# A change to a kernel

A Trainium2 kernel in Tile. Each change is traced through the code before it is run; then its result is given, and at the end why.

## The inputs

From the reference program:

~~~python
kernel_name = 'mk_prb_d1_jaxref_r8_c9dc63'
_drawn_inputs = setup_inputs
def setup_inputs(seed: int=0):
    np.random.seed(seed)
    _w = jnp.asarray
    def _L0_attn_setup():
        import jax, jax.numpy as jnp
        import numpy as np
        HEADS = 16
        SCALE = 8.0
        EPS = 1e-12
        def _l2norm(t):
            n = jnp.sqrt(jnp.sum(t * t, axis=-1, keepdims=True))
            return t / jnp.maximum(n, EPS)
        key = jax.random.key(seed)
        k0, k1, k2, k3, k4 = jax.random.split(key, 5)
        b, n, d = (1, 512, 128)
        w_scale = 1.0 / np.sqrt(d)
        return {'x': jax.random.normal(k0, (b, n, d), dtype=jnp.float32), 'Wq': jax.random.normal(k1, (d, d), dtype=jnp.float32) * w_scale, 'Wk': jax.random.normal(k2, (d, d), dtype=jnp.float32) * w_scale, 'Wv': jax.random.normal(k3, (d, d), dtype=jnp.float32) * w_scale, 'Wo': jax.random.normal(k4, (d, d), dtype=jnp.float32) * w_scale}
    _L0_attn_in = _L0_attn_setup()
    def _L0_ffn_setup():
        import jax, jax.numpy as jnp
        import numpy as np
        B, S, H, M, E, K = (4, 256, 128, 512, 8, 2)
        key = jax.random.key(seed)
        ks = jax.random.split(key, 6)
        x = jax.random.normal(ks[0], (B, S, H), dtype=jnp.float32)
        Wr = jax.random.normal(ks[1], (E, H), dtype=jnp.float32) * (1.0 / np.sqrt(H))
        W1 = jax.random.normal(ks[2], (E, M, H), dtype=jnp.float32) * np.sqrt(2.0 / (H + M))
        b1 = jax.random.normal(ks[3], (E, M), dtype=jnp.float32) * 1e-06
        W2 = jax.random.normal(ks[4], (E, H, M), dtype=jnp.float32) * np.sqrt(2.0 / (H + M))
        b2 = jax.random.normal(ks[5], (E, H), dtype=jnp.float32) * 1e-06
        return {'x': x, 'Wr': Wr, 'W1': W1, 'b1': b1, 'W2': W2, 'b2': b2}
    _L0_ffn_in = _L0_ffn_setup()
    _d = {'L0_attn_x': _L0_attn_in['x'], 'L0_attn_Wq': _L0_attn_in['Wq'], 'L0_attn_Wk': _L0_attn_in['Wk'], 'L0_attn_Wv': _L0_attn_in['Wv'], 'L0_attn_Wo': _L0_attn_in['Wo'], 'L0_ffn_Wr': _L0_ffn_in['Wr'], 'L0_ffn_W1': _L0_ffn_in['W1'], 'L0_ffn_b1': _L0_ffn_in['b1'], 'L0_ffn_W2': _L0_ffn_in['W2'], 'L0_ffn_b2': _L0_ffn_in['b2']}
    _x0 = _d['L0_attn_x']
    _d['L0_attn_x'] = jax.random.normal(jax.random.fold_in(jax.random.key(seed), 1), (16, 512, 128), dtype=_x0.dtype)
    del _x0
    return _d
def setup_inputs(seed=0):
    import zlib
    import numpy as np
    out = dict(_drawn_inputs(seed))
    spreads = {}
    factors = {}
    for name, (base, spread) in spreads.items():
        noise = np.random.default_rng([zlib.crc32(name.encode()), seed]).standard_normal(out[name].shape)
        drawn = base * np.exp(spread * noise) if base else spread * noise
        out[name] = jnp.asarray(drawn.astype(out[name].dtype))
    for name, factor in factors.items():
        out[name] = (out[name] * factor).astype(out[name].dtype)
    return out
~~~

## The kernel

This version passes the check below.

~~~python
from contextlib import ExitStack
import concourse.bass as bass
import concourse.tile as tile
from concourse import mybir
from concourse.bass import ts
from concourse.masks import make_identity
from concourse._compat import with_exitstack
F32 = mybir.dt.float32
I32 = mybir.dt.int32
AF = mybir.ActivationFunctionType
ALU = mybir.AluOpType
AX = mybir.AxisListType
PSUM = bass.MemoryType.PSUM
HEADS = 16
SCALE = 8.0
L2_EPS = 1e-12
LN_EPS = 1e-5
@with_exitstack
def attention_moe_kernel(
    ctx: ExitStack,
    tc: tile.TileContext,
    x: bass.AP,
    wq: bass.AP,
    wk: bass.AP,
    wv: bass.AP,
    wo: bass.AP,
    wrT: bass.AP,
    w1T: bass.AP,
    b1T: bass.AP,
    w2T: bass.AP,
    b2: bass.AP,
    out: bass.AP,
):
    nc = tc.nc
    B, S, D = x.shape
    E = wrT.shape[1]
    M = w1T.shape[2]
    P = 128
    NC = S // P
    NM = M // P
    DH = D // HEADS
    VW = 32
    NQKV = 3 * D
    NG = 4
    GB = 4
    LAG = 1
    T = B * S
    NT = B * NC
    BT = 2 * P
    NB = 2 * T // BT + E - 1
    NR = 3
    NFILL = -(-NB * BT // (P * NR))
    SLOTS = NFILL * P * NR
    ROW = D + 2
    FIRST = B - 3
    const = ctx.enter_context(tc.tile_pool(name="const", bufs=1))
    keep = ctx.enter_context(tc.tile_pool(name="keep", bufs=1))
    x_sb = []
    def load_x(b):
        t = keep.tile([P, NC, D], F32, tag=f"x{b}", name=f"x{b}")
        nc.sync.dma_start(t, x[b].rearrange("(c p) d -> p c d", p=P))
        x_sb.append(t)
    wall = const.tile([P, NQKV], F32, name="wall")
    wr_sb = const.tile([P, 32], F32, name="wr_sb")
    wo_sb = const.tile([P, D], F32, name="wo_sb")
    b1_sb = const.tile([P, E, NM], F32, name="b1_sb")
    nc.vector.memset(wr_sb, 0.0)
    nc.scalar.dma_start(wr_sb[:, :E], wrT)
    for n, w in enumerate((wq, wk, wv)):
        nc.scalar.dma_start(wall[:, n * D : (n + 1) * D], w)
    nc.scalar.dma_start(wo_sb, wo)
    nc.scalar.dma_start(b1_sb, b1T)
    for b in range(B):
        load_x(b)
    dram = ctx.enter_context(
        tc.tile_pool(name="dram", bufs=1, space=bass.MemoryType.DRAM)
    )
    slots = dram.tile([SLOTS, ROW], F32, name="slots")
    results = dram.tile([2 * T, D], F32, name="results")
    ident = const.tile([P, P], F32, name="ident")
    make_identity(nc, ident)
    hm4 = const.tile([P, NG, P // (NG * DH)], F32, name="hm4")
    nc.gpsimd.memset(hm4, 1.0)
    for sign, base in ((1, 0), (-1, DH - 1)):
        nc.gpsimd.affine_select(
            out=hm4,
            in_=hm4,
            compare_op=ALU.is_ge,
            fill=0.0,
            base=base,
            pattern=[[-sign * DH, NG], [-sign * NG * DH, P // (NG * DH)]],
            channel_multiplier=sign,
        )
    hmask = const.tile([P, NG], F32, name="hmask")
    nc.vector.tensor_reduce(hmask, hm4, AX.X, ALU.add)
    tri = const.tile([P, E, E], F32, name="tri")
    nc.gpsimd.memset(tri, 1.0)
    nc.gpsimd.affine_select(
        out=tri,
        in_=tri,
        compare_op=ALU.is_gt,
        fill=0.0,
        base=0,
        pattern=[[1, E], [-1, E]],
        channel_multiplier=0,
    )
    xnT = [keep.tile([P, S], F32, tag=f"xnT{b}", name=f"xnT{b}") for b in range(B)]
    wsel = keep.tile([P, 2, NT], F32, name="wsel")
    pos = keep.tile([P, 2, NT], I32, name="pos")
    bexp = keep.tile([P, NB], F32, name="bexp")
    bexp_i = keep.tile([P, NB], I32, name="bexp_i")
    bias1 = keep.tile([P, NB, NM], F32, name="bias1")
    mv = keep.tile([P, NT, 2], F32, name="mv")
    rstd = keep.tile([P, NT], F32, name="rstd")
    with ExitStack() as actx:
        actx.enter_context(
            tc.manual_schedule(engines={mybir.EngineType.PE, mybir.EngineType.SP})
        )
        pool = lambda name, bufs, **kw: actx.enter_context(
            tc.tile_pool(name=name, bufs=bufs, **kw)
        )
        p2 = pool("p2", 2)
        sm = pool("sm", 2)
        exp_p = pool("exp_p", 5)
        ps_sim = pool("ps_sim", 3, space=PSUM)
        ps_av = pool("ps_av", 1, space=PSUM)
        ps_m = pool("ps_m", 1, space=PSUM)
        def misc(name):
            return ps_m.tile([P, 512], F32, tag="misc", name=name)
        def stats(b0):
            for b in range(b0, b0 + GB):
                st = sm.tile([P, NC, 6], F32, tag="st", name=f"st{b}")
                for c in range(NC):
                    nc.vector.bn_stats(st[:, c], x_sb[b][:, c])
                    nc.vector.bn_aggr(mv[:, b * NC + c], st[:, c])
            cols = slice(b0 * NC, (b0 + GB) * NC)
            sd = sm.tile([P, GB * NC], F32, tag="sd", name=f"sd{b0}")
            nc.vector.tensor_scalar_add(sd, mv[:, cols, 1], LN_EPS)
            nc.scalar.activation(sd, sd, AF.Sqrt)
            nc.vector.reciprocal(rstd[:, cols], sd)
        vaugs = [
            p2.tile([P, NC, HEADS, VW], F32, tag=f"vaug{n}", name=f"vaug{n}", bufs=1)
            for n in range(2)
        ]
        def normalise(b):
            if b % GB == 0:
                stats(b)
            for c in range(NC):
                i = b * NC + c
                nc.gpsimd.tensor_scalar(
                    rows[:, i, :D], x_sb[b][:, c], mv[:, i, 0:1], rstd[:, i : i + 1],
                    ALU.subtract, ALU.mult,
                )
            half = ps_sim.tile([P, 2, S], F32, tag="sim", name=f"xnt{b}")
            for c in range(NC):
                nc.tensor.transpose(half[:, 0, ts(c, P)], rows[:, b * NC + c, :D], ident)
            nc.scalar.copy(xnT[b], half[:, 0])
        def route(b0):
            n = GB * NC
            cols = slice(b0 * NC, b0 * NC + n)
            lt = misc(f"lt{b0}")
            for g in range(GB):
                nc.tensor.matmul(
                    lt[32 * g : 32 * g + 32], wr_sb, xnT[b0 + g], start=True, stop=True
                )
            ltT = p2.tile([P, S], F32, tag="oa", name=f"ltT{b0}")
            nc.vector.tensor_copy(ltT, lt)
            half = ps_sim.tile([P, 2, S], F32, tag="sim", name=f"lg{b0}")
            for c in range(NC):
                nc.tensor.transpose(half[:, 0, ts(c, P)], ltT[:, ts(c, P)], ident)
            three = [P, n, E]
            def new(name, shape=three):
                return rs.tile(shape, F32, tag=name, name=f"{name}{b0}")
            lg, val, pr = new("lg"), new("val"), new("pr")
            nc.vector.tensor_copy(
                lg.rearrange("p (g c) e -> p c g e", g=GB),
                half[:, 0].rearrange("p (c g w) -> p c g w", g=GB, w=32)[:, :, :, :E],
            )
            wide = lambda t: t.unsqueeze(2).to_broadcast(three)
            tops, seen = [], lg
            for k in range(2):
                mx, at = new(f"mx{k}", [P, n]), new(f"at{k}", [P, n])
                sel = sels[k][:, cols]
                nc.vector.tensor_reduce(mx, seen, AX.X, ALU.max)
                nc.vector.tensor_tensor(val, seen, wide(mx), ALU.is_equal)
                nc.vector.tensor_mul(val, val, back_e.unsqueeze(1).to_broadcast(three))
                nc.vector.tensor_reduce(at, val, AX.X, ALU.max)
                nc.vector.tensor_tensor(sel, val, wide(at), ALU.is_equal)
                if not k:
                    nc.vector.tensor_scalar(
                        rows[:, cols, D + 1], at, -1.0, float(E), ALU.mult, ALU.add
                    )
                    rest = new("rest")
                    nc.vector.scalar_tensor_tensor(
                        rest, sel, -3.0e38, lg, ALU.mult, ALU.add
                    )
                    seen = rest
                tops.append(mx)
            nc.vector.tensor_sub(pr, lg, wide(tops[0]))
            nc.scalar.activation(pr, pr, AF.Exp)
            two = new("two", [P, 2, n])
            for k in range(2):
                nc.vector.tensor_sub(two[:, k], tops[k], tops[0])
            nc.scalar.activation(two, two, AF.Exp)
            sums = new("sums", [P, n])
            nc.vector.tensor_reduce(sums, pr, AX.X, ALU.add)
            nc.vector.reciprocal(sums, sums)
            nc.vector.tensor_mul(
                two, two, sums.unsqueeze(1).to_broadcast([P, 2, n])
            )
            nc.vector.tensor_add(sums, two[:, 0], two[:, 1])
            nc.vector.reciprocal(sums, sums)
            nc.vector.tensor_mul(
                wsel[:, :, cols], two, sums.unsqueeze(1).to_broadcast([P, 2, n])
            )
        def place():
            def wide(name, n=NT):
                t = exp_p.tile([P, 2, S], F32, tag="ex", name=name)
                return t.rearrange("p a s -> p (a s)")[:, : n * E].rearrange(
                    "p (n e) -> p n e", e=E
                )
            both = wide("both")
            nc.vector.tensor_add(both, sels[0], sels[1])
            half = ps_sim.tile([P, 2, S], F32, tag="sim", name="before")
            before, count = half[:, 0].rearrange("p (n e) -> p n e", e=E), half[:, 1]
            for e in range(E):
                nc.tensor.matmul(
                    count[:NT, e : e + 1], both[:, :, e], ones[:, 0:1],
                    start=True, stop=True,
                )
            cnt = rs.tile([NT, E], F32, tag="cnt", name="cnt")
            nc.vector.tensor_copy(cnt, count[:NT, :E])
            early = wide("early")[:NT]
            nc.vector.tensor_mul(
                early,
                cnt.unsqueeze(1).to_broadcast([NT, NT, E]),
                upper[:NT, :NT].unsqueeze(2).to_broadcast([NT, NT, E]),
            )
            nc.tensor.matmul(before, upper, both, start=True, stop=False)
            nc.tensor.matmul(before, ones[:NT], early, start=False, stop=True)
            total = misc("total")
            nc.tensor.matmul(total[:, :E], ones[:NT], cnt, start=True, stop=True)
            many = T // BT
            more = rs.tile([P, E, many], F32, tag="more", name="more")
            nblk = rs.tile([P, E], F32, tag="nblk", name="nblk")
            start = rs.tile([P, E], F32, tag="start", name="start")
            end = rs.tile([P, E], F32, tag="end", name="end")
            tot = rs.tile([P, E], F32, tag="tot", name="tot")
            nc.vector.tensor_copy(tot, total[:, :E])
            nc.vector.tensor_tensor(
                more,
                tot.unsqueeze(2).to_broadcast([P, E, many]),
                steps_bt.unsqueeze(1).to_broadcast([P, E, many]),
                ALU.is_gt,
            )
            nc.vector.tensor_reduce(nblk, more, AX.X, ALU.add)
            sq = rs.tile([P, E, E], F32, tag="sq", name="sq")
            nc.vector.tensor_mul(
                sq, tri, nblk.unsqueeze(1).to_broadcast([P, E, E])
            )
            nc.vector.tensor_reduce(start, sq, AX.X, ALU.add)
            nc.vector.tensor_add(end, start, nblk)
            nc.vector.tensor_single_scalar(start, start, float(BT), ALU.mult)
            slot = wide("slot")
            nc.vector.tensor_add(
                slot, before, start.unsqueeze(1).to_broadcast([P, NT, E])
            )
            for k in range(2):
                mine = wide(f"mine{k}")
                at = rs.tile([P, NT], F32, tag="slot_k", name=f"slot_k{k}")
                nc.vector.tensor_mul(mine, slot, sels[k])
                nc.vector.tensor_reduce(at, mine, AX.X, ALU.add)
                nc.vector.tensor_copy(pos[:, k], at)
            past = wide("past", NB)
            nc.vector.tensor_tensor(
                past,
                iota_b.unsqueeze(2).to_broadcast([P, NB, E]),
                end.unsqueeze(1).to_broadcast([P, NB, E]),
                ALU.is_ge,
            )
            nc.vector.tensor_reduce(bexp, past, AX.X, ALU.add)
            nc.vector.tensor_scalar_min(bexp, bexp, float(E - 1))
            nc.vector.tensor_copy(bexp_i, bexp)
            nc.vector.tensor_tensor(
                past,
                bexp.unsqueeze(2).to_broadcast([P, NB, E]),
                iota_b[:, :E].unsqueeze(1).to_broadcast([P, NB, E]),
                ALU.is_equal,
            )
            for m in range(NM):
                part_m = wide(f"part_m{m}", NB)
                nc.vector.tensor_mul(
                    part_m, past, b1_sb[:, :, m].unsqueeze(1).to_broadcast([P, NB, E])
                )
                nc.vector.tensor_reduce(bias1[:, :, m], part_m, AX.X, ALU.add)
        sent = []
        def send(k, i):
            sent.append(nc.gpsimd.indirect_dma_start(
                slots[:, :],
                bass.IndirectOffsetOnAxis(ap=pos[:, k, i : i + 1], axis=0),
                rows[:, i],
                None,
            ))
            apart(sent[-1], "sent")
        def apart(ins, group):
            tc.declare_no_dep(ins.ins, group=group, reason="rows of their own")
            tc.add_to_no_dep_group(group, ins.ins)
        live = {}
        def prep(b):
            st = live[b] = {}
            qkv = p2.tile([P, NC, NQKV], F32, tag="qkv", name=f"qkv{b}")
            vaug = vaugs[b % 2]
            qkn = p2.tile([P, NC, 2 * D], F32, tag="qkn", name=f"qkn{b}")
            qT = p2.tile([P, S], F32, tag="qT", name=f"qT{b}")
            kT = p2.tile([P, NG, S], F32, tag="kT", name=f"kT{b}")
            st.update(vaug=vaug, qT=qT, kT=kT)
            def proj(c):
                pp = misc(f"proj{b}_{c}")
                nc.tensor.matmul(
                    pp[:, :NQKV], xnT[b][:, ts(c, P)], wall, start=True, stop=True
                )
                nc.scalar.copy(qkv[:, c], pp[:, :NQKV])
            def l2norm():
                nc.gpsimd.tensor_copy(
                    vaug[:, :, :, 0:DH],
                    qkv[:, :, 2 * D : 3 * D].rearrange("p c (h d) -> p c h d", d=DH),
                )
                nc.gpsimd.tensor_mul(qkn, qkv[:, :, : 2 * D], qkv[:, :, : 2 * D])
                ss = sm.tile([P, NC, 2 * HEADS], F32, tag="ss", name=f"ss{b}")
                nc.vector.tensor_reduce(
                    ss, qkn.rearrange("p c (h d) -> p c h d", d=DH), AX.X, ALU.add
                )
                nc.vector.tensor_scalar_max(ss, ss, L2_EPS * L2_EPS)
                nc.scalar.activation(ss, ss, AF.Sqrt)
                rn = sm.tile([P, NC, 2 * HEADS], F32, tag="rn", name=f"rn{b}")
                nc.vector.reciprocal(rn, ss)
                nc.vector.tensor_mul(
                    qkn.rearrange("p c (h d) -> p c h d", d=DH),
                    qkv[:, :, : 2 * D].rearrange("p c (h d) -> p c h d", d=DH),
                    rn.unsqueeze(3).to_broadcast([P, NC, 2 * HEADS, DH]),
                )
            def tq():
                pt = misc(f"qt{b}")
                for c in range(NC):
                    nc.tensor.transpose(pt[:, ts(c, P)], qkn[:, c, :D], ident)
                nc.vector.tensor_copy(qT, pt)
            def tk():
                pt = misc(f"kt{b}")
                for c in range(NC):
                    nc.tensor.transpose(pt[:, ts(c, P)], qkn[:, c, D:], ident)
                nc.vector.tensor_copy(kT[:, NG - 1], pt)
                for r in range(NG):
                    nc.vector.tensor_scalar_mul(
                        kT[:, r], kT[:, NG - 1], hmask[:, r : r + 1]
                    )
            return [lambda c=c: proj(c) for c in range(NC)] + [
                l2norm, gap, gap, gap, gap, tq, tk,
            ]
        def gap():
            pass
        def part(b, r, av):
            oa = p2.tile([P, S], F32, tag="oa", name=f"oa{b}_{r}")
            nc.vector.tensor_copy(oa, av)
            def back():
                pt = misc(f"back{b}_{r}")
                for c in range(NC):
                    nc.tensor.transpose(pt[:, ts(c, P)], oa[:, ts(c, P)], ident)
                sums = pt.rearrange("p (a v) -> p a v", v=VW)
                den = sm.tile([P, NC * NG], F32, tag="den", name=f"den{b}_{r}")
                nc.vector.reciprocal(den, sums[:, :, DH])
                o = live[b]["o"].rearrange("p c (g r d) -> p (c g) r d", r=NG, d=DH)
                nc.vector.tensor_mul(
                    o[:, :, r],
                    sums[:, :, 0:DH],
                    den.unsqueeze(2).to_broadcast([P, NC * NG, DH]),
                )
            return [gap, back]
        def finish(b):
            st = live[b]
            oT = p2.tile([P, S], F32, tag="oT", name=f"oT{b}")
            def to():
                pt = misc(f"ot{b}")
                for c in range(NC):
                    nc.tensor.transpose(pt[:, ts(c, P)], st["o"][:, c], ident)
                nc.scalar.copy(oT, pt)
            def wout():
                po = misc(f"po{b}")
                for c in range(NC):
                    nc.tensor.matmul(
                        po[:, ts(c, P)], oT[:, ts(c, P)], wo_sb, start=True, stop=True
                    )
                xb = x_sb[b].rearrange("p c d -> p (c d)")
                nc.vector.tensor_add(xb, po, xb)
                del live[b]
            return [gap, to, gap, wout] + ([lambda: combine(b)] if b >= FIRST else [])
        stages = (((0, 0),), ((1, 0), (3, (NC - 1) * P)), ((2, 0),))
        def scores(b, r, stage):
            st = live[b]
            blocks = stages[stage]
            width = sum((NC - j) * P for j, _ in blocks)
            halves = [
                ps_sim.tile([P, 2, S], F32, tag="sim", name=f"sim{b}_{r}_{stage}_{n}")
                for n in range(2)
            ]
            for j, col in blocks:
                for g in range(NG):
                    rows = slice(32 * g, 32 * g + 32)
                    nc.tensor.matmul(
                        halves[g // 2][:, g % 2, col : col + (NC - j) * P],
                        st["kT"][rows, r, ts(j, P)],
                        st["qT"][rows, j * P :],
                        start=True,
                        stop=True,
                    )
            exps = []
            for n, half in enumerate(halves):
                ex = exp_p.tile([P, 2, S], F32, tag="ex", name=f"ex{b}_{r}_{stage}_{n}")
                nc.scalar.activation(
                    ex[:, :, :width], half[:, :, :width], AF.Exp, scale=SCALE
                )
                for _, col in blocks:
                    diag = ex[:, :, col : col + P]
                    nc.gpsimd.affine_select(
                        out=diag,
                        in_=diag,
                        compare_op=ALU.is_ge,
                        fill=0.0,
                        base=0,
                        pattern=[[0, 2], [1, P]],
                        channel_multiplier=-1,
                    )
                exps.append(ex)
            return exps
        def weigh(b, r, stage, ex, av):
            vaug = live[b]["vaug"]
            for j, col in stages[stage]:
                for g in range(NG):
                    nc.tensor.matmul(
                        av[32 * g : 32 * g + VW, j * P :],
                        vaug[:, j, NG * g + r],
                        ex[g // 2][:, g % 2, col : col + (NC - j) * P],
                        start=(j == 0),
                        stop=(j == 2),
                    )
        rctx = ExitStack()
        rs = rctx.enter_context(tc.tile_pool(name="rs", bufs=1))
        rows = rs.tile([P, NT, ROW], F32, name="rows")
        sels = [
            rs.tile([P, NT, E], F32, tag=f"sel{k}", name=f"sel{k}") for k in range(2)
        ]
        ones = rs.tile([P, P], F32, name="ones")
        nc.gpsimd.memset(ones, 1.0)
        upper = rs.tile([P, P], F32, name="upper")
        nc.gpsimd.affine_select(
            out=upper, in_=ones, compare_op=ALU.is_gt, fill=0.0, base=0,
            pattern=[[1, P]], channel_multiplier=-1,
        )
        count_up = rs.tile([P, NB], I32, name="count_up")
        iota_b = rs.tile([P, NB], F32, name="iota_b")
        steps_bt = rs.tile([P, T // BT], F32, name="steps_bt")
        back_e = rs.tile([P, E], F32, name="back_e")
        fill = rs.tile([P, NR, ROW], F32, name="fill")
        def counting(out, n, first, step, per_partition):
            nc.gpsimd.iota(
                count_up[:, :n], pattern=[[step, n]], base=first,
                channel_multiplier=per_partition,
            )
            nc.vector.tensor_copy(out, count_up[:, :n])
        nc.gpsimd.memset(fill, 0.0)
        nc.gpsimd.memset(fill[:, :, D : D + 1], float(2 * T))
        for k in range(NFILL):
            nc.scalar.dma_start(
                slots[k * P * NR : (k + 1) * P * NR].rearrange("(p r) w -> p r w", r=NR),
                fill,
            )
        counting(rows[:, :, D], NT, 0, 2 * P, 2)
        counting(iota_b, NB, 0, 1, 0)
        counting(steps_bt, T // BT, 0, BT, 0)
        counting(back_e, E, E, -1, 0)
        for t in vaugs:
            nc.gpsimd.memset(t, 0.0)
            nc.gpsimd.memset(t[:, :, :, DH : DH + 1], 1.0)
        for b in range(B):
            normalise(b)
            if b % GB == GB - 1:
                route(b - GB + 1)
        place()
        sends = [lambda k=k, i=i: send(k, i) for i in range(NT) for k in range(2)]
        for step in prep(0):
            step()
        pending = []
        ends, steps = [], []
        def go():
            if sends:
                sends.pop(0)()
            step = ends.pop(0) if ends else gap
            if step is gap and steps:
                step = steps.pop(0)
            step()
        def weigh_pending():
            b, r, stage, ex, av = pending.pop(0)
            weigh(b, r, stage, ex, av)
            if stage == len(stages) - 1:
                ends.extend(part(b, r, av) + (finish(b) if r == NG - 1 else []))
        def open_experts():
            for name, bufs in (("w_p", 3), ("g_p", 2), ("y_p", 3)):
                ep[name] = actx.enter_context(tc.tile_pool(name=name, bufs=bufs))
        ep = {}
        def fetch(i):
            e = nc.sync.value_load(bexp_i[0:1, i : i + 1], min_val=0, max_val=E - 1)
            xg = ep["w_p"].tile([P, 2, ROW], F32, tag="xg", name=f"xg{i}")
            w1 = ep["w_p"].tile([P, M], F32, tag="w1", name=f"w1_{i}")
            w2 = ep["w_p"].tile([P, NM, D], F32, tag="w2", name=f"w2_{i}")
            bb = ep["w_p"].tile([P, D], F32, tag="bb", name=f"bb{i}")
            nc.sync.dma_start(
                xg, slots[i * BT : (i + 1) * BT].rearrange("(c p) w -> p c w", p=P)
            )
            nc.sync.dma_start(w1, w1T[:, bass.ds(e, 1)].rearrange("p a m -> p (a m)"))
            nc.sync.dma_start(
                w2, w2T[:, bass.ds(e, 1)].rearrange("p a m d -> p (a m) d")
            )
            nc.sync.dma_start(bb, b2[bass.ds(e, 1)].to_broadcast([P, D]))
            return xg, w1, w2, bb
        def turn(i, got):
            xg = got[0]
            pt = misc(f"xgt{i}")
            for c in range(2):
                nc.tensor.transpose(pt[:, ts(c, P)], xg[:, c, :D], ident)
            xgT = ep["g_p"].tile([P, BT], F32, tag="xgT", name=f"xgT{i}")
            nc.vector.tensor_copy(xgT, pt[:, :BT])
            return xgT
        def hidden(i, got, xgT):
            half = ps_sim.tile([P, 2, S], F32, tag="sim", name=f"ph{i}")
            ph = half.rearrange("p a (b s) -> p (a b) s", s=BT)
            gT = ep["g_p"].tile([P, NM, BT], F32, tag="gT", name=f"gT{i}")
            for m in range(NM):
                nc.tensor.matmul(
                    ph[:, m], got[1][:, ts(m, P)], xgT, start=True, stop=True
                )
                nc.scalar.activation(
                    gT[:, m], ph[:, m], AF.Gelu, bias=bias1[:, i, m : m + 1]
                )
            return gT
        def mix(i, got, gT):
            xg, _, w2, bb = got
            to = ep["y_p"].tile([P, 2], I32, tag="to", name=f"to{i}")
            nc.vector.scalar_tensor_tensor(
                to, xg[:, :, D + 1], bexp[:, i : i + 1], xg[:, :, D],
                ALU.not_equal, ALU.add,
            )
            av = ps_av.tile([P, S], F32, tag="av", name=f"py{i}")
            py = av.rearrange("p (c d) -> p c d", d=D)
            for c in range(2):
                for m in range(NM):
                    nc.tensor.matmul(
                        py[:, c], gT[:, m, ts(c, P)], w2[:, m],
                        start=(m == 0), stop=(m == NM - 1),
                    )
            y = ep["y_p"].tile([P, 2, D], F32, tag="y", name=f"y{i}")
            nc.vector.tensor_add(
                y, py[:, :2], bb.unsqueeze(1).to_broadcast([P, 2, D])
            )
            for c in range(2):
                apart(
                    nc.gpsimd.indirect_dma_start(
                        results[:, :],
                        bass.IndirectOffsetOnAxis(ap=to[:, c : c + 1], axis=0),
                        y[:, c],
                        None,
                        bounds_check=2 * T - 1,
                        oob_is_err=False,
                    ),
                    "results",
                )
        def experts():
            got = {0: fetch(0)}
            xgT = {0: turn(0, got[0])}
            ahead = None
            for i in range(NB):
                if i + 1 < NB:
                    got[i + 1] = fetch(i + 1)
                gT = hidden(i, got[i], xgT.pop(i))
                if i + 1 < NB:
                    xgT[i + 1] = turn(i + 1, got[i + 1])
                if ahead is not None:
                    mix(*ahead)
                ahead = (i, got.pop(i), gT)
            mix(*ahead)
        back_in = {}
        def bring(b):
            yt = ep["g_p"].tile([P, NC, 2, D], F32, tag="yt", name=f"yt{b}")
            nc.sync.dma_start(
                yt,
                results[2 * S * b : 2 * S * (b + 1)].rearrange(
                    "(c p k) d -> p c k d", p=P, k=2
                ),
            )
            back_in[b] = yt
        def combine(b):
            if not back_in:
                bring(b)
            if b + 1 < B:
                bring(b + 1)
            yt = back_in.pop(b)
            for c in range(NC):
                i = b * NC + c
                for k in range(2):
                    nc.vector.scalar_tensor_tensor(
                        x_sb[b][:, c], yt[:, c, k], wsel[:, k, i : i + 1], x_sb[b][:, c],
                        ALU.mult, ALU.add,
                    )
            nc.sync.dma_start(out[b].rearrange("(c p) d -> p c d", p=P), x_sb[b])
        def flush():
            while pending:
                weigh_pending()
            while ends or steps:
                go()
        for b in range(B):
            if b + 1 < B:
                steps += prep(b + 1)
            if b == FIRST:
                flush()
                while sends:
                    go()
                rctx.close()
                open_experts()
                experts()
                late = [lambda n=n: combine(n) for n in range(FIRST)]
            live[b]["o"] = p2.tile([P, NC, D], F32, tag="o", name=f"o{b}")
            for r in range(NG):
                av = None
                for stage in range(len(stages)):
                    if stage == 0:
                        av = ps_av.tile([P, S], F32, tag="av", name=f"av{b}_{r}")
                    ex = scores(b, r, stage)
                    go()
                    pending.append((b, r, stage, ex, av))
                    if len(pending) > LAG:
                        weigh_pending()
                    go()
                    if b >= FIRST and late:
                        late.pop(0)()
            while steps:
                go()
        flush()
        while late:
            late.pop(0)()
def kernel(**inputs):
    import numpy as np
    import concourse.bacc as bacc
    from concourse.bass_utils import run_bass_kernel_spmd
    P = 128
    w1 = np.asarray(inputs["L0_ffn_W1"])
    w2 = np.asarray(inputs["L0_ffn_W2"])
    b1 = np.asarray(inputs["L0_ffn_b1"])
    E, M, D = w1.shape
    laid_out = {
        "x": inputs["L0_attn_x"],
        "wq": inputs["L0_attn_Wq"],
        "wk": inputs["L0_attn_Wk"],
        "wv": inputs["L0_attn_Wv"],
        "wo": inputs["L0_attn_Wo"],
        "wrT": np.asarray(inputs["L0_ffn_Wr"]).T,
        "w1T": w1.transpose(2, 0, 1),
        "b1T": b1.reshape(E, M // P, P).transpose(2, 0, 1),
        "w2T": w2.reshape(E, D, M // P, P).transpose(3, 0, 2, 1),
        "b2": inputs["L0_ffn_b2"],
    }
    nc = bacc.Bacc("TRN2", target_bir_lowering=False, num_devices=1)
    arrays, args = {}, []
    for name, a in laid_out.items():
        a = np.ascontiguousarray(a)
        arrays[f"in_{name}_dram"] = a
        args.append(
            nc.dram_tensor(
                f"in_{name}_dram", a.shape, mybir.dt.from_np(a.dtype), kind="ExternalInput"
            ).ap()
        )
    shape = np.asarray(inputs["L0_attn_x"]).shape
    args.append(nc.dram_tensor("out_0_dram", shape, F32, kind="ExternalOutput").ap())
    with tile.TileContext(nc) as tc:
        attention_moe_kernel(tc, *args)
    r = run_bass_kernel_spmd(nc, [arrays], core_ids=[0])
    return r.results[0]["out_0_dram"]
~~~

## The check

Each version is built for the chip and then run in the instruction-level simulator with its race detector on. The run must end, and the outputs must be finite and agree with the reference within bounds. A version can fail by a data race, a semaphore race, a deadlock, NaN or inf, wrong values, a read of memory that it has not written, or a refusal by the build. The simulator fills memory that was never written with NaN and refuses most reads of bytes that still belong to an earlier tile. Tile gives a tile its slot at its first write; tiles of one tag take their slots in the order in which the code first writes them, while other ready work may be reordered; a deadlock over slots is found when the kernel is built.

## Change 1, to the kernel above

~~~diff
--- before.py
+++ after.py
@@ -112,6 +112,7 @@
     bias1 = keep.tile([P, NB, NM], F32, name="bias1")
     mv = keep.tile([P, NT, 2], F32, name="mv")
     rstd = keep.tile([P, NT], F32, name="rstd")
+    shift = keep.tile([P, NT], F32, name="shift")
     with ExitStack() as actx:
         actx.enter_context(
             tc.manual_schedule(engines={mybir.EngineType.PE, mybir.EngineType.SP})
@@ -138,43 +139,46 @@
             nc.vector.tensor_scalar_add(sd, mv[:, cols, 1], LN_EPS)
             nc.scalar.activation(sd, sd, AF.Sqrt)
             nc.vector.reciprocal(rstd[:, cols], sd)
+            nc.vector.scalar_tensor_tensor(
+                shift[:, cols], mv[:, cols, 0], -1.0, rstd[:, cols], ALU.mult, ALU.mult
+            )
         vaugs = [
             p2.tile([P, NC, HEADS, VW], F32, tag=f"vaug{n}", name=f"vaug{n}", bufs=1)
             for n in range(2)
         ]
         def normalise(b):
-            if b % GB == 0:
-                stats(b)
             for c in range(NC):
                 i = b * NC + c
-                nc.gpsimd.tensor_scalar(
-                    rows[:, i, :D], x_sb[b][:, c], mv[:, i, 0:1], rstd[:, i : i + 1],
-                    ALU.subtract, ALU.mult,
-                )
-            half = ps_sim.tile([P, 2, S], F32, tag="sim", name=f"xnt{b}")
+                nc.scalar.activation(
+                    rows[:, i, :D], x_sb[b][:, c], AF.Identity,
+                    bias=shift[:, i : i + 1], scale=rstd[:, i : i + 1],
+                )
+            pt = misc(f"xnt{b}")
             for c in range(NC):
-                nc.tensor.transpose(half[:, 0, ts(c, P)], rows[:, b * NC + c, :D], ident)
-            nc.scalar.copy(xnT[b], half[:, 0])
-        def route(b0):
-            n = GB * NC
-            cols = slice(b0 * NC, b0 * NC + n)
+                nc.tensor.transpose(pt[:, ts(c, P)], rows[:, b * NC + c, :D], ident)
+            nc.scalar.copy(xnT[b], pt)
+        def logits(b0):
             lt = misc(f"lt{b0}")
             for g in range(GB):
                 nc.tensor.matmul(
                     lt[32 * g : 32 * g + 32], wr_sb, xnT[b0 + g], start=True, stop=True
                 )
-            ltT = p2.tile([P, S], F32, tag="oa", name=f"ltT{b0}")
-            nc.vector.tensor_copy(ltT, lt)
-            half = ps_sim.tile([P, 2, S], F32, tag="sim", name=f"lg{b0}")
+            ltT[b0] = p2.tile([P, S], F32, tag="oa", name=f"ltT{b0}")
+            nc.vector.tensor_copy(ltT[b0], lt)
+        ltT = {}
+        def route(b0):
+            n = GB * NC
+            cols = slice(b0 * NC, b0 * NC + n)
+            pt = misc(f"lg{b0}")
             for c in range(NC):
-                nc.tensor.transpose(half[:, 0, ts(c, P)], ltT[:, ts(c, P)], ident)
+                nc.tensor.transpose(pt[:, ts(c, P)], ltT[b0][:, ts(c, P)], ident)
             three = [P, n, E]
             def new(name, shape=three):
                 return rs.tile(shape, F32, tag=name, name=f"{name}{b0}")
             lg, val, pr = new("lg"), new("val"), new("pr")
             nc.vector.tensor_copy(
                 lg.rearrange("p (g c) e -> p c g e", g=GB),
-                half[:, 0].rearrange("p (c g w) -> p c g w", g=GB, w=32)[:, :, :, :E],
+                pt.rearrange("p (c g w) -> p c g w", g=GB, w=32)[:, :, :, :E],
             )
             wide = lambda t: t.unsqueeze(2).to_broadcast(three)
             tops, seen = [], lg
@@ -293,15 +297,16 @@
                     part_m, past, b1_sb[:, :, m].unsqueeze(1).to_broadcast([P, NB, E])
                 )
                 nc.vector.tensor_reduce(bias1[:, :, m], part_m, AX.X, ALU.add)
-        sent = []
+        selects, sends = [], []
         def send(k, i):
-            sent.append(nc.gpsimd.indirect_dma_start(
-                slots[:, :],
-                bass.IndirectOffsetOnAxis(ap=pos[:, k, i : i + 1], axis=0),
-                rows[:, i],
-                None,
-            ))
-            apart(sent[-1], "sent")
+            with tc.issue_after(selects[-1].ins):
+                dma = nc.gpsimd.indirect_dma_start(
+                    slots[:, :],
+                    bass.IndirectOffsetOnAxis(ap=pos[:, k, i : i + 1], axis=0),
+                    rows[:, i],
+                    None,
+                )
+            apart(dma, "sent")
         def apart(ins, group):
             tc.declare_no_dep(ins.ins, group=group, reason="rows of their own")
             tc.add_to_no_dep_group(group, ins.ins)
@@ -420,7 +425,7 @@
                 )
                 for _, col in blocks:
                     diag = ex[:, :, col : col + P]
-                    nc.gpsimd.affine_select(
+                    selects.append(nc.gpsimd.affine_select(
                         out=diag,
                         in_=diag,
                         compare_op=ALU.is_ge,
@@ -428,7 +433,7 @@
                         base=0,
                         pattern=[[0, 2], [1, P]],
                         channel_multiplier=-1,
-                    )
+                    ))
                 exps.append(ex)
             return exps
         def weigh(b, r, stage, ex, av):
@@ -469,7 +474,7 @@
         nc.gpsimd.memset(fill, 0.0)
         nc.gpsimd.memset(fill[:, :, D : D + 1], float(2 * T))
         for k in range(NFILL):
-            nc.scalar.dma_start(
+            nc.sync.dma_start(
                 slots[k * P * NR : (k + 1) * P * NR].rearrange("(p r) w -> p r w", r=NR),
                 fill,
             )
@@ -480,19 +485,27 @@
         for t in vaugs:
             nc.gpsimd.memset(t, 0.0)
             nc.gpsimd.memset(t[:, :, :, DH : DH + 1], 1.0)
-        for b in range(B):
-            normalise(b)
-            if b % GB == GB - 1:
-                route(b - GB + 1)
-        place()
-        sends = [lambda k=k, i=i: send(k, i) for i in range(NT) for k in range(2)]
+        stats(0)
+        normalise(0)
         for step in prep(0):
             step()
+        normalise(1)
+        for b in range(GB, B, GB):
+            stats(b)
+        router = []
+        for b in range(B):
+            if b > 1:
+                router.append(lambda b=b: normalise(b))
+            if b % GB == GB - 1:
+                router.append(lambda b=b - GB + 1: logits(b))
+                router.append(lambda b=b - GB + 1: route(b))
+        router.append(place)
+        router.append(lambda: sends.extend(
+            lambda k=k, i=i: send(k, i) for i in range(NT) for k in range(2)
+        ))
         pending = []
         ends, steps = [], []
         def go():
-            if sends:
-                sends.pop(0)()
             step = ends.pop(0) if ends else gap
             if step is gap and steps:
                 step = steps.pop(0)
@@ -503,7 +516,7 @@
             if stage == len(stages) - 1:
                 ends.extend(part(b, r, av) + (finish(b) if r == NG - 1 else []))
         def open_experts():
-            for name, bufs in (("w_p", 3), ("g_p", 2), ("y_p", 3)):
+            for name, bufs in (("w_p", 3), ("g_p", 2), ("y_p", 6)):
                 ep[name] = actx.enter_context(tc.tile_pool(name=name, bufs=bufs))
         ep = {}
         def fetch(i):
@@ -537,6 +550,7 @@
                 nc.tensor.matmul(
                     ph[:, m], got[1][:, ts(m, P)], xgT, start=True, stop=True
                 )
+            for m in range(NM):
                 nc.scalar.activation(
                     gT[:, m], ph[:, m], AF.Gelu, bias=bias1[:, i, m : m + 1]
                 )
@@ -580,6 +594,9 @@
                 if i + 1 < NB:
                     got[i + 1] = fetch(i + 1)
                 gT = hidden(i, got[i], xgT.pop(i))
+                if pending:
+                    weigh_pending()
+                go()
                 if i + 1 < NB:
                     xgT[i + 1] = turn(i + 1, got[i + 1])
                 if ahead is not None:
@@ -619,9 +636,8 @@
             if b + 1 < B:
                 steps += prep(b + 1)
             if b == FIRST:
-                flush()
                 while sends:
-                    go()
+                    sends.pop(0)()
                 rctx.close()
                 open_experts()
                 experts()
@@ -634,6 +650,10 @@
                         av = ps_av.tile([P, S], F32, tag="av", name=f"av{b}_{r}")
                     ex = scores(b, r, stage)
                     go()
+                    if router:
+                        router.pop(0)()
+                    if sends:
+                        sends.pop(0)()
                     pending.append((b, r, stage, ex, av))
                     if len(pending) > LAG:
                         weigh_pending()
~~~

### Trace

1. Hunks, in order.
 - `shift` [P,64] joins `keep`; `stats` fills it.
 - `normalise` drops its `stats` call, computes rows with a ScalarE Identity, and transposes into `misc` instead of a `sim` half.
 - `route` is split into `logits` (`misc`, tag `oa`) and `route` (`misc`).
 - `send` gains `issue_after(selects[-1].ins)`; `selects` collects the masks.
 - The `slots` fills go from ScalarE's queue to SP's.
 - The prologue keeps `stats`, normalise(0), prep(0) and normalise(1); the rest goes to `router`, one item per stage.
 - `go` no longer sends; the loop pops one send per stage.
 - `y_p` has 6 bufs; `hidden` does four matmuls, then four Gelus.
 - `experts` weighs pending work and calls `go`; `flush()` before it is gone.

2. Constants: B=16, S=512, NC=4, NT=64, T=8192, BT=256, NB=64+7=71, FIRST=13. Each b runs 4×3=12 stages.

3. Is the arithmetic the same? `shift = (mean * -1) * rstd`, and ACTIVATE gives `scale*x + bias = (x-mean)*rstd`. Both pointer operands are [P,1] fp32 in SBUF, which the Trainium skill's ScalarE page allows. `mv[:, cols, 0]` is written by `bn_aggr`, and `rstd[:, cols]` by the reciprocal, both before the new instruction. Columns 0..15 come from stats(0), the others from stats(4), stats(8) and stats(12), all emitted before the loop. The operands are legal and written.

4. Router order: iterations 0,1 normalise(2),(3); 2,3 logits(0), route(0); 4-7 normalise(4..7); 8,9 logits and route; 10-13 normalise(8..11); 14,15; 16-19 normalise(12..15); 20,21; 22 `place`; 23 the lambda that fills `sends`. Does each prep find its `xnT`? prep(1) runs in b=0 and normalise(1) is in the prologue. prep(2) is queued at iteration 12, after normalise(2) at 0. prep(15) comes far later. Each normalise reads `x_sb[b]` before `wout(b)` overwrites it: wout(0) comes after iteration 12, wout(1) after 24, and normalise(15) is at 19. Ordered.

5. Are 128 sends issued? Iteration 23 extends the list and sends one at once; 23 to 155 gives 133 chances. The list is empty before `rctx.close()`, and the `while sends` loop covers any rest. `selects[-1]` exists from iteration 0 and is earlier in the trace than the send, so the added edge makes no cycle. The `sent` group waives edges only among sends; the fills are outside it, so fill before send, and send before fetch, stay tracked. The fills on SP wait for `fill`'s memsets on GpSimd, which wait for nothing on SP.

6. Tag `oa` has 2 slots. `ltT` lives from logits to route, for example iterations 2 to 3, 8 to 9, 14 to 15 and 20 to 21. Each logits falls on stage 2. A part's `oa` is written in stage 0's `weigh_pending`, and `back` reads it in stage 1's first `go`. So at logits no part's `oa` is outstanding in the code, and route at stage 0 is popped before that stage's weigh. Two slots suffice.

7. `misc` has one slot. Each new user fills it and copies it out inside one call: normalise to `xnT`, logits to `ltT`, route to `lg`, place to `tot`. No second misc tile is opened between fill and copy. The four 32-partition matmuls of logits are single start/stop groups in separate quadrants. In route the view `(c g w)` is 4·4·32=512 columns, matching.

8. `place` now runs with attention in flight. Are five `ex` slots enough? At iteration 22 (b=1, r=3, stage 1), the pending pair of iteration 21 and the current pair hold four. `both` takes the fifth. `early` is written before the PE matmul that reads it, and the weigh that frees the pending pair follows that matmul in the fixed PE order. Does `early` starve? PE's order is the count matmuls, `matmul(before, upper, both, start=True, stop=False)`, then the matmul on `early`. The first two kinds do not need `early`, and they are `both`'s last readers. `cnt` needs only the count matmuls. So `both` is freed and `early` can take its slot from the free pool. A fixed rotation would instead make `early` wait for iteration 21's first tile and lock up; the allocator is described as a free pool, so this closes.

9. The rest of `place`: `slot` takes the slot of `early`. `mine0` then finds four ex tiles plus `slot`, and waits for the pending pair. PE's next work is `total`, which needs `misc` and `cnt`, then weigh of iteration 21; neither needs `mine0`. That frees two: `mine0`, `mine1`. `past` follows `mine0`'s release, and the four `part_m` follow in turn. Iteration 23's scores need two of three `sim` slots. `before` may hold one until the `slot` addition, and iteration 22's two are freed by their Exps, which had slots ahead of `both`. Its own ex pair waits for place's VectorE work only. No cycle.

10. PSUM of `before`: the count goes to `half[:, 1]`, another bank, so its `start=True` clears nothing of the accumulating `half[:, 0]`. Per the Trainium skill's PSUM page the clear is confined to one bank.

11. At b=13 without `flush`: one item is pending, (12, 3, 2), and steps hold prep(14)'s 11 entries. `experts` at i=0 runs hidden(0), then weighs it; the first `py` in `av` comes at i=1 after `part` has copied `av` to `oa`. prep(14)'s l2norm writes `vaugs[0]`, last read by b=12's weigh, already emitted. `live[12]` is deleted by wout(12) within the 71 calls of `go`. Combine(12) is popped from `late` only after `experts`, so `x_sb[12]` holds its sum. None of these tiles is in `rs`, whose space the expert pools reuse.

12. PE at the start of `experts` waits for `xg`, so for all sends. Those wait on selects of iterations up to about 150, on `pos`, `rows` and nothing later on PE. Closed.

13. `hidden`: four matmuls of 256 columns, two per bank, each start and stop alone. A later start clears bits and leaves data, so the first result stays. Gelu reads after.

14. Space, bytes per partition. keep 69312 with `shift` 256; const 3168; p2 69632; sm 2496; exp_p 20480: 165088. rs: rows 33280, sels 4096, ones and upper 1024, counters and steps 736, fill 1568, route tiles 2496, place tiles 1696: 44896. Total 209984, under about 208 KiB. Expert pools: 16992+18432+6336=41760, less than rs. PSUM is still 6+1+1 banks.

15. Weighing: no wrong value, missing write or unordered access was found. The riskiest new access is `early`'s first write with four attention tiles held; it closes by `matmul(before, upper, both, ...)` preceding the matmul on `early`, given free-pool slots. The remaining risk is a build deadlock there. Forecast: it passes.

Verdict before the run: it passes the check (chance of passing: 80 in 100).

### Result

The version passed the check. It also gave the right result on a Trainium2 chip.

## Why change 1 passed

A near version read memory that it had not written, or went out of bounds:

~~~text
RuntimeError: Attempt to read data for sbuf tensor xnT1_123 (id: 31) accessed memory that's uninitialized
~~~

From that version to this one:

~~~diff
--- before.py
+++ after.py
@@ -490,9 +490,10 @@
         for step in prep(0):
             step()
+        normalise(1)
         for b in range(GB, B, GB):
             stats(b)
         router = []
         for b in range(B):
-            if b:
+            if b > 1:
                 router.append(lambda b=b: normalise(b))
             if b % GB == GB - 1:
~~~

The easiest break is `xnT[1]`. `prep(1)` joins `steps` at the start of b=0. In iteration 0 the order is `scores`, `go()`, then `router.pop(0)()`. That first `go()` pops `proj(0)` of `prep(1)`, whose matmul reads `xnT[b][:, ts(c, P)]` with b=1. The prologue call `normalise(1)` has already written that tile through `nc.scalar.copy(xnT[b], pt)`.

The near version lacked that call and had `if b:`, so `normalise(1)` was the router's first item. It came after the `go()` that reads the tile. The message names `xnT1_123` as uninitialized, which matches the two differing lines.

From b=2 on the margin is wide: `normalise(2)` runs in iteration 0 and `prep(2)` is queued at iteration 12; `normalise(15)` runs in iteration 19 and `prep(15)` is queued at 168. The kernel before the change called `normalise(b)` for every b before `prep(0)`.

The deciding rule, shown by the code and the message: the write of a tile must come earlier in the program than its first read, since dependency tracking cannot order a read behind a write issued later.

The trace in hindsight. The forecast was right. Step 4 decided it: it places `normalise(1)` in the prologue ahead of `prep(1)` and recounts the router slots. Recounting confirms 133 chances for 128 sends, and 209984 bytes. Step 8 rested on slots coming from a free pool rather than a fixed rotation. The build's success settles that no slot deadlock arises around `early`. The last step ranked `early` as riskiest; the near version's run shows `xnT1` to be the place that broke.

To carry over. When up-front work is moved into a queue popped one item per loop turn, check for each tile that its writer's turn precedes its first reader's, counting the order of the pops inside a single turn, and test the first turn above all.
